# A change to a kernel

A Trainium2 kernel in Tile for eight cores. Each change is traced through the code before it is run; then its result is given, and at the end why.

## The reference

~~~python
import numpy as np
import jax
import jax.numpy as jnp
def _softmax(x, axis=-1):
    return jax.nn.softmax(x, axis=axis)
def _gelu(x):
    return jax.nn.gelu(x, approximate=True)
def _silu(x):
    return jax.nn.silu(x)
def _sigmoid(x):
    return jax.nn.sigmoid(x)
def _layernorm(x, axis=-1, eps=1e-05):
    m = jnp.mean(x, axis=axis, keepdims=True)
    v = jnp.var(x, axis=axis, keepdims=True)
    return (x - m) / jnp.sqrt(v + eps)
def _scatter_add(tgt, idx, src, axis=0):
    return tgt.at[idx].add(src)
def _segment_sum(src, seg, n):
    return jax.ops.segment_sum(src, seg, n)
kernel_name = 'mk_flamingo_gated_d1_seqx_r4_2f8323'
def setup_float32(seed: int=0):
    np.random.seed(seed)
    _w = jnp.asarray
    def _rec_inputs():
        import jax
        import jax.numpy as jnp
        _rk = jax.random.key(0)
        x = -7.109e-05 + 0.9999 * jax.random.normal(jax.random.fold_in(_rk, 1), (16, 128, 1024), jnp.float32)
        _lenS = 128 - jax.random.randint(jax.random.fold_in(_rk, 7), (16,), 0, max(1, 128 // 4) + 1, jnp.int32)
        _lenS2 = 128 - jax.random.randint(jax.random.fold_in(_rk, 8), (16,), 0, max(1, 128 // 4) + 1, jnp.int32)
        _ctx_4096P = jax.random.normal(jax.random.fold_in(_rk, 11), (16, 16, 1024), jnp.float32)
        _ctx_4096c = jax.random.dirichlet(jax.random.fold_in(_rk, 511), 0.3 * jnp.ones((16,), jnp.float32), (16, 128))
        _ctx_4096t = jnp.einsum('bsk,bkd->bsd', _ctx_4096c, _ctx_4096P)
        _ctx_4096t = _ctx_4096t * jax.lax.rsqrt(jnp.mean(jnp.square(_ctx_4096t)) + 1e-12) * 0.953939
        ctx_4096 = -2.6191e-05 + 0.999952 * (_ctx_4096t + 0.3 * jax.random.normal(jax.random.fold_in(_rk, 611), (16, 128, 1024), jnp.float32))
        _g = jax.random.normal(jax.random.fold_in(_rk, 9001), (2, 1), jnp.float32)
        _g = jnp.sign(_g) * jnp.maximum(jnp.abs(_g), 1.0) + (_g == 0) * 1.0
        g_xattn = _g[0]
        g_ffn = _g[1]
        return (x, ctx_4096, g_xattn, g_ffn)
    x, ctx_4096, g_xattn, g_ffn = _rec_inputs()
    def _L0_xattn_setup():
        import jax, jax.numpy as jnp
        import numpy as np
        TEXT_DIM = 1024
        FEATURE_DIM = 1024
        def _xavier_uniform(key, shape):
            fan_in, fan_out = (shape[1], shape[0])
            limit = float(np.sqrt(6.0 / (fan_in + fan_out)))
            return jax.random.uniform(key, shape, jnp.float32, -limit, limit)
        key = jax.random.key(0)
        k1, k2, k3, k4 = jax.random.split(key, 4)
        text = jax.random.normal(k1, (8, 512, TEXT_DIM), jnp.float32)
        features = jax.random.normal(k2, (8, 144, FEATURE_DIM), jnp.float32)
        Wq = _xavier_uniform(k3, (FEATURE_DIM, TEXT_DIM))
        bq = jnp.zeros((FEATURE_DIM,), jnp.float32)
        Wk = _xavier_uniform(k4, (FEATURE_DIM, FEATURE_DIM))
        bk = jnp.zeros((FEATURE_DIM,), jnp.float32)
        return {'text': text, 'features': features, 'Wq': Wq, 'bq': bq, 'Wk': Wk, 'bk': bk}
    _L0_xattn_all = _L0_xattn_setup()
    _L0_xattn_in = {k: v for k, v in _L0_xattn_all.items() if k in ('Wq', 'bq', 'Wk', 'bk')}
    del _L0_xattn_all
    def _L0_ffn_setup():
        import jax, jax.numpy as jnp
        import numpy as np
        IN_F = 1024
        OUT_F = 1024
        RANK = 8
        NUM_EXPERTS = 64
        TOP_K = 16
        ROUTER_DIM = 16
        ALPHA = 32
        SCALING = ALPHA / TOP_K
        BOTTLENECK = NUM_EXPERTS * RANK
        key = jax.random.key(0)
        ks = jax.random.split(key, 5)
        x = jax.random.normal(ks[0], (4, 1024, IN_F), dtype=jnp.float32)
        bound_a = float(np.sqrt(6.0 / IN_F))
        A_w = jax.random.uniform(ks[1], (BOTTLENECK, IN_F), jnp.float32, -bound_a, bound_a)
        B_w = jax.random.normal(ks[2], (OUT_F, BOTTLENECK), dtype=jnp.float32) * 0.02
        Wq_w = jax.random.normal(ks[3], (ROUTER_DIM, IN_F), dtype=jnp.float32) * 0.02
        keys = jax.random.normal(ks[4], (NUM_EXPERTS, ROUTER_DIM), dtype=jnp.float32) * 0.01
        return {'x': x, 'A_w': A_w, 'B_w': B_w, 'Wq_w': Wq_w, 'keys': keys}
    _L0_ffn_all = _L0_ffn_setup()
    _L0_ffn_in = {k: v for k, v in _L0_ffn_all.items() if k in ('A_w', 'B_w', 'Wq_w', 'keys')}
    del _L0_ffn_all
    return {'x': x, 'ctx_4096': ctx_4096, 'g_xattn': g_xattn, 'g_ffn': g_ffn, 'L0_xattn_Wq': _L0_xattn_in['Wq'], 'L0_xattn_bq': _L0_xattn_in['bq'], 'L0_xattn_Wk': _L0_xattn_in['Wk'], 'L0_xattn_bk': _L0_xattn_in['bk'], 'L0_ffn_A_w': _L0_ffn_in['A_w'], 'L0_ffn_B_w': _L0_ffn_in['B_w'], 'L0_ffn_Wq_w': _L0_ffn_in['Wq_w'], 'L0_ffn_keys': _L0_ffn_in['keys']}
def reference_float32(x, ctx_4096, g_xattn, g_ffn, L0_xattn_Wq, L0_xattn_bq, L0_xattn_Wk, L0_xattn_bk, L0_ffn_A_w, L0_ffn_B_w, L0_ffn_Wq_w, L0_ffn_keys):
    import jax
    import jax.numpy as jnp
    def _L0_xattn_ref(text, features, Wq, bq, Wk, bk):
        import jax, jax.numpy as jnp
        import numpy as np
        TEXT_DIM = 1024
        FEATURE_DIM = 1024
        def _xavier_uniform(key, shape):
            fan_in, fan_out = (shape[1], shape[0])
            limit = float(np.sqrt(6.0 / (fan_in + fan_out)))
            return jax.random.uniform(key, shape, jnp.float32, -limit, limit)
        Q = jnp.einsum('btx,dx->btd', text, Wq) + bq
        K = jnp.einsum('bpx,dx->bpd', features, Wk) + bk
        scale = 1.0 / jnp.sqrt(jnp.asarray(K.shape[-1], K.dtype))
        scores = jnp.einsum('btd,bpd->btp', Q, K) * scale
        attn = jax.nn.softmax(scores, axis=-1)
        attended = jnp.einsum('btp,bpd->btd', attn, features)
        return attended
    def _L0_ffn_ref(x, A_w, B_w, Wq_w, keys):
        import jax, jax.numpy as jnp
        import numpy as np
        IN_F = 1024
        OUT_F = 1024
        RANK = 8
        NUM_EXPERTS = 64
        TOP_K = 16
        ROUTER_DIM = 16
        ALPHA = 32
        SCALING = ALPHA / TOP_K
        BOTTLENECK = NUM_EXPERTS * RANK
        q = jnp.einsum('bsd,rd->bsr', x, Wq_w)
        scores = jnp.einsum('bsr,er->bse', q, keys)
        top_vals, top_idx = jax.lax.top_k(scores, TOP_K)
        top_w = jax.nn.softmax(top_vals, axis=-1)
        gate = jnp.sum(jax.nn.one_hot(top_idx, NUM_EXPERTS, dtype=top_w.dtype) * top_w[..., None], axis=-2)
        z = jnp.einsum('bsd,nd->bsn', x, A_w)
        z = z.reshape(*z.shape[:-1], NUM_EXPERTS, RANK)
        z_gated = (z * gate[..., None]).reshape(*z.shape[:-2], BOTTLENECK)
        out = jnp.einsum('bsn,on->bso', z_gated, B_w) * SCALING
        return out
    x = x + jnp.tanh(g_xattn[0]) * _L0_xattn_ref(_layernorm(x, axis=-1), ctx_4096, L0_xattn_Wq, L0_xattn_bq, L0_xattn_Wk, L0_xattn_bk)
    x = x + jnp.tanh(g_ffn[0]) * _L0_ffn_ref(_layernorm(x, axis=-1), L0_ffn_A_w, L0_ffn_B_w, L0_ffn_Wq_w, L0_ffn_keys)
    return x
_drawn_inputs = setup_float32
def setup_float32(seed=0):
    import zlib
    import numpy as np
    out = dict(_drawn_inputs(seed))
    spreads = {'L0_xattn_bq': (0.0, 0.52), 'L0_xattn_bk': (0.0, 0.8)}
    factors = {}
    for name, (base, spread) in spreads.items():
        noise = np.random.default_rng([zlib.crc32(name.encode()), seed]).standard_normal(out[name].shape)
        drawn = base * np.exp(spread * noise) if base else spread * noise
        out[name] = jnp.asarray(drawn.astype(out[name].dtype))
    for name, factor in factors.items():
        out[name] = (out[name] * factor).astype(out[name].dtype)
    return out
def setup_inputs():
    return {k: jnp.asarray(v).astype(jnp.bfloat16) for k, v in setup_float32(0).items()}
def reference(**inputs):
    out = reference_float32(**{k: v.astype(jnp.float32) for k, v in inputs.items()})
    return jax.tree.map(lambda v: v.astype(jnp.bfloat16), out)
~~~

## The kernel

This version passes the check below.

~~~python
import concourse.bass as bass
from concourse import mybir
from concourse.libnrt import (
    PhysicalAddress,
    get_dma_mask_from_physical,
    logical_to_physical_core_id,
)
from concourse.masks import make_identity
BF = mybir.dt.bfloat16
F32 = mybir.dt.float32
AF = mybir.ActivationFunctionType
OP = mybir.AluOpType
AX = mybir.AxisListType
EPS = 1e-5
NEG = -3.0e38
ALL8 = ("core_a", "core_b", "hbm")
def input_shard_spec():
    return {
        "x": (ALL8, None, None),
        "ctx_4096": (ALL8, None, None),
        "L0_xattn_Wq": (None, ("core_a", "core_b")),
        "L0_xattn_Wk": (None, "hbm"),
        "L0_ffn_A_w": (ALL8, None),
        "L0_ffn_B_w": (ALL8, None),
    }
def _to_rank0(arm):
    rank = arm.logical % 8
    me = int(arm) % 128
    dst = logical_to_physical_core_id(arm.logical - rank, arm.node_id_4, trn_type="TRN2")
    pa = PhysicalAddress.from_phys(dst)
    return rank, pa, get_dma_mask_from_physical(me, dst)
def kernel(tc, ins, outs):
    nc = tc.nc
    x, ctx = ins["x"], ins["ctx_4096"]
    Wq, Wk = ins["L0_xattn_Wq"], ins["L0_xattn_Wk"]
    bq = ins["L0_xattn_bq"]
    A, B = ins["L0_ffn_A_w"], ins["L0_ffn_B_w"]
    Wr, keys = ins["L0_ffn_Wq_w"], ins["L0_ffn_keys"]
    gx, gf = ins["g_xattn"], ins["g_ffn"]
    out = outs[0]
    GROUPS = [list(range(8))]
    PIECES = ((0, 0, 512), (0, 512, 512), (1, 0, 256), (1, 512, 512), (1, 256, 256))
    HEAD = ((1, 2, 1), (2, 5, 2), (5, 7, 1), (3, 4, 1), (7, 8, 1))
    PART = ((1, 3, 1), (4, 7, 1), (3, 8, 4))
    TAIL = ((1, 2, 1), (2, 5, 2), (5, 7, 1), (3, 8, 4))
    RUNS = [[range(*g) for g in gs] for gs in (HEAD, HEAD, PART, TAIL, PART)]
    with (
        tc.sbuf_pool(name="main", bufs=1) as sb,
        tc.sbuf_pool(name="work", bufs=2) as wk,
        tc.psum_pool(name="ps", bufs=4) as ps,
        tc.psum_pool(name="acc", bufs=1) as pacc,
    ):
        m_cols = (128, 128, 256)
        mall = [sb.tile([128, 8, 2 * n + n // 128], BF, name=f"mall{j}") for j, n in enumerate(m_cols)]
        wall_a = sb.tile([128, 8, 512], BF, name="wall_a")
        wall_b = sb.tile([128, 8, 512], BF, name="wall_b")
        gat = [
            [sb.tile([128, len(g), PIECES[p][2]], BF, name=f"gat{p}_{g[0]}") for g in RUNS[p]] for p in range(5)
        ]
        wq_sb = sb.tile([128, 8, 256], BF, name="wq_sb")
        wk_sb = [sb.tile([128, 8, 256], BF, name=f"wk_sb{c}") for c in range(2)]
        bq_sb = sb.tile([128, 8], BF, name="bq_sb")
        xs = [sb.tile([128, 1024], BF, name=f"xs{b}") for b in range(2)]
        cs = [sb.tile([128, 1024], BF, name=f"cs{b}") for b in range(2)]
        a_sb = sb.tile([64, 1024], BF, name="a_sb")
        b_sb = sb.tile([128, 512], BF, name="b_sb")
        wr_sb = sb.tile([16, 1024], BF, name="wr_sb")
        key_sb = sb.tile([64, 16], BF, name="key_sb")
        g_sb = sb.tile([128, 2], BF, name="g_sb")
        wq_v = Wq.rearrange("(p k) c -> p k c", k=8)
        wk_v = Wk.rearrange("(p k) c -> p k c", k=8)
        k_lo, k_hi = slice(0, 4), slice(4, 8)
        nc.sync.dma_start(wk_sb[0][:, k_lo, :], wk_v[:, k_lo, 0:256])
        nc.scalar.dma_start(wq_sb[:, k_lo, :], wq_v[:, k_lo, :])
        nc.sync.dma_start(wk_sb[0][:, k_hi, :], wk_v[:, k_hi, 0:256])
        nc.scalar.dma_start(wq_sb[:, k_hi, :], wq_v[:, k_hi, :])
        nc.scalar.dma_start(bq_sb[:], bq.rearrange("(p k) -> p k", k=8))
        nc.sync.dma_start(xs[0][:], x[0])
        nc.sync.dma_start(wk_sb[1][:, k_lo, :], wk_v[:, k_lo, 256:512])
        nc.sync.dma_start(wk_sb[1][:, k_hi, :], wk_v[:, k_hi, 256:512])
        nc.sync.dma_start(xs[1][:], x[1])
        nc.scalar.preload_act_table_set("natural_log_exp_and_others")
        nc.sync.dma_start(wr_sb[:], Wr[:, :])
        nc.sync.dma_start(key_sb[:], keys[:, :])
        nc.sync.dma_start(g_sb[:, 0:1], gx[:].partition_broadcast(128))
        nc.sync.dma_start(g_sb[:, 1:2], gf[:].partition_broadcast(128))
        warm = sb.tile([128, 512], BF, name="warm")
        nc.vector.memset(warm[:], 0.0)
        eps_t = sb.tile([128, 1], F32, name="eps_t")
        nc.vector.memset(eps_t[:], EPS)
        ident = sb.tile([128, 128], BF, name="ident")
        make_identity(nc, ident[:])
        x2p = [[pacc.tile([128, 512], F32, name=f"x2_{b}{h}") for h in range(2)] for b in range(2)]
        with tc.collective(
            replica_groups=GROUPS,
            shared_outs=[t[:] for t in (*mall, wall_a, wall_b, *(t for g in gat for t in g))],
            sems=25,
        ) as cc:
            s_m, s_wa, s_wb = cc.sems[0:3], cc.sems[3], cc.sems[4]
            s_g = [cc.sems[5:10], cc.sems[10:15], cc.sems[15:18], cc.sems[18:22], cc.sems[22:25]]
            def clear_banks():
                for i in range(7):
                    b, h = divmod(i % 4, 2)
                    nc.tensor.matmul(x2p[b][h][:], warm[:, 0:128], warm[:], start=True, stop=True)
            def keep_warm(n):
                pw = ps.tile([128, 512], F32, name="pw", tag="ps")
                for _ in range(n):
                    nc.tensor.matmul(pw[:], warm[:, 0:128], warm[:], start=True, stop=True)
            def m_acc(c, i):
                return x2p[0][0][:, i * 256 : (i + 1) * 256] if c == 0 else x2p[1][i][:, 0:256]
            def m_mm(c, k0, k1):
                for k in range(k0, k1):
                    for i in range(2):
                        nc.tensor.matmul(
                            m_acc(c, i), wq_sb[:, k, i * 128 : (i + 1) * 128], wk_sb[c][:, k, :],
                            start=False, stop=(k == 7), skip_group_check=True,
                        )
            def m_send(j, between=()):
                c, n = (0, 128) if j < 2 else (1, 256)
                c0 = 128 * j if j < 2 else 0
                mine = sb.tile([128, 2 * n + n // 128], BF, name=f"mine{j}")
                if c == 0:
                    nc.scalar.copy(
                        mine[:, 0:256].rearrange("p (i n) -> p i n", i=2),
                        x2p[0][0][:].rearrange("p (i n) -> p i n", i=2)[:, :, c0 : c0 + 128],
                    )
                else:
                    for i in range(2):
                        nc.scalar.copy(mine[:, i * 256 : (i + 1) * 256], m_acc(c, i))
                for f in between:
                    f()
                pu = ps.tile([128, 2], F32, name=f"pu{j}", tag="ps")
                for y in range(n // 128):
                    for k in range(8):
                        nc.tensor.matmul(
                            pu[:, y : y + 1], wk_sb[c][:, k, c0 + y * 128 : c0 + (y + 1) * 128], bq_sb[:, k : k + 1],
                            start=(k == 0), stop=(k == 7),
                        )
                nc.scalar.mul(mine[:, 2 * n : 2 * n + n // 128], pu[:, 0 : n // 128], 1.0 / 32)
                inc = cc.remote_dma_broadcast_einops(mall[j][:], mine[:], remote_sem=s_m[j], repeat="R p f -> S p R f")
                cc.wait_inc(s_m[j], inc, acquire=[mall[j][:]])
            xnT = sb.tile([128, 8, 2, 128], BF, name="xnT")
            rstd1 = [sb.tile([128, 1], F32, name=f"rstd1_{b}") for b in range(2)]
            h1 = [sb.tile([128, 1], F32, name=f"hl_{b}") for b in range(2)]
            st1 = [sb.tile([128, 2, 6], F32, name=f"st{b}") for b in range(2)]
            mv1 = [sb.tile([128, 2], F32, name=f"mv{b}") for b in range(2)]
            xn = [sb.tile([128, 1024], BF, name=f"xn{b}") for b in range(2)]
            def ln1_stats(b, h):
                nc.vector.bn_stats(st1[b][:, h, :], xs[b][:, h * 512 : (h + 1) * 512])
            def ln1_rstd(b):
                nc.vector.bn_aggr(mv1[b][:], st1[b][:].rearrange("p a b -> p (a b)"))
                ln = wk.tile([128, 1], F32, name="ln")
                nc.scalar.activation(ln[:], mv1[b][:, 1:2], AF.Ln, bias=eps_t[:])
                nc.scalar.activation(rstd1[b][:], ln[:], AF.Exp, scale=-0.5)
                nc.scalar.mul(h1[b][:], ln[:], 0.5)
            def ln1_xn(b):
                nc.vector.tensor_scalar(xn[b][:], xs[b][:], mv1[b][:, 0:1], rstd1[b][:], OP.subtract, OP.mult)
            def xn_trans(b):
                px = [ps.tile([128, 4, 128], BF, name=f"px{j}", tag="ps") for j in range(2)]
                for k in range(8):
                    nc.tensor.transpose(px[k // 4][:, k % 4, :], xn[b][:, k * 128 : (k + 1) * 128], ident[:])
                nc.vector.tensor_copy(xnT[:, 0:4, b, :], px[0][:])
                (nc.vector.tensor_copy if b else nc.scalar.copy)(xnT[:, 4:8, b, :], px[1][:])
            wm_a = sb.tile([128, 512], BF, name="wm_a")
            wm_b = sb.tile([128, 512], BF, name="wm_b")
            asum = sb.tile([64, 1], F32, name="asum")
            ac = sb.tile([64, 1024], BF, name="ac")
            def a_sum():
                nc.scalar.activation(ac[:], a_sb[:], AF.Identity, accum_out=asum[:])
            def a_center():
                nc.vector.tensor_scalar(asum[:], asum[:], 1.0 / 1024, None, OP.mult)
                nc.vector.tensor_scalar(ac[:], a_sb[:], asum[:], None, OP.subtract)
            def a_share():
                pa = ps.tile([128, 8, 64], BF, name="pa", tag="ps")
                for k in range(8):
                    nc.tensor.transpose(pa[:, k, :], ac[:, k * 128 : (k + 1) * 128], ident[:64, :64])
                nc.vector.tensor_copy(wm_a[:], pa[:].rearrange("p k n -> p (k n)"))
                inc = cc.remote_dma_broadcast_einops(wall_a[:], wm_a[:], remote_sem=s_wa, repeat="R p f -> S p R f")
                cc.wait_inc(s_wa, inc, acquire=[wall_a[:]])
            def b_share():
                pb = ps.tile([128, 4, 128], BF, name="pb", tag="ps")
                for k in range(4):
                    nc.tensor.transpose(pb[:, k, :], b_sb[:, k * 128 : (k + 1) * 128], ident[:])
                nc.scalar.mul(wm_b[:], pb[:].rearrange("p k n -> p (k n)"), tg[:, 1:2])
            def b_send():
                inc = cc.remote_dma_broadcast_einops(wall_b[:], wm_b[:], remote_sem=s_wb, repeat="R p f -> S p R f")
                cc.wait_inc(s_wb, inc, acquire=[wall_b[:]])
            gT = sb.tile([128, 8, 256], BF, name="gT")
            uf = [sb.tile([128, 2, n // 128], F32, name=f"uf{j}") for j, n in enumerate(m_cols)]
            flip = [0]
            T = [dict(), dict()]
            def g_tile(h, yy, b, act=None, bank=None, k0=0, k1=8):
                j, y2 = (yy, 0) if yy < 2 else (2, yy - 2)
                fresh = bank is not None
                if fresh:
                    c0 = 256 + h * 128
                    pg = x2p[1][bank][:, c0 : c0 + 128]
                elif k0:
                    pg = T[b]["pg", h, yy]
                else:
                    pg = ps.tile([128, 128], F32, name="pg", tag="ps")[:]
                T[b]["pg", h, yy] = pg
                for k in range(k0, k1):
                    ab, i = divmod(k, 2)
                    c0 = i * m_cols[j] + y2 * 128
                    nc.tensor.matmul(
                        pg, mall[j][:, ab * 2 + h, c0 : c0 + 128], xnT[:, k, b, :],
                        start=(k == 0 and not fresh), stop=(k == 7), skip_group_check=fresh,
                    )
                if k1 < 8:
                    return
                dst = gT[:, h * 4 + yy, b * 128 : (b + 1) * 128]
                flip[0] ^= 1
                if act is not None:
                    flip[0] = act
                if flip[0]:
                    nc.scalar.activation(dst, pg, AF.Identity, bias=uf[j][:, h, y2 : y2 + 1], scale=1.0 / 32)
                else:
                    nc.vector.tensor_scalar(dst, pg, 1.0 / 32, uf[j][:, h, y2 : y2 + 1], OP.mult, OP.add)
            cT = sb.tile([128, 8, 2, 128], BF, name="cT")
            def c_trans(b, j):
                pc = ps.tile([128, 4, 128], BF, name=f"pc{j}", tag="ps")
                for k in range(4):
                    c0 = (4 * j + k) * 128
                    nc.tensor.transpose(pc[:, k, :], cs[b][:, c0 : c0 + 128], ident[:])
                T[b]["pc"] = pc
                if not (b and j):
                    c_evac(b, j)
            def c_evac(b, j):
                (nc.scalar.copy if j else nc.vector.tensor_copy)(cT[:, 4 * j : 4 * j + 4, b, :], T[b]["pc"][:])
            tg = sb.tile([128, 2], F32, name="tg")
            tgr = [sb.tile([128, 1], F32, name=f"tgr{b}") for b in range(2)]
            def gates():
                neg1 = sb.tile([128, 2], F32, name="neg1")
                nc.gpsimd.memset(neg1[:], -1.0)
                nc.gpsimd.tensor_scalar(tg[:], g_sb[:], 40.0, None, OP.min)
                nc.scalar.activation(tg[:], tg[:], AF.Exp, scale=2.0)
                nc.gpsimd.tensor_scalar(tg[:], tg[:], 1.0, None, OP.add)
                nc.gpsimd.tensor_tensor(tg[:], tg[:], neg1[:], OP.pow)
                nc.gpsimd.tensor_scalar(tg[:], tg[:], -2.0, 1.0, OP.mult, OP.add)
                for b in range(2):
                    nc.gpsimd.tensor_scalar(tgr[b][:], tg[:, 0:1], rstd1[b][:], None, OP.mult)
                nc.gpsimd.tensor_scalar(tg[:, 1:2], tg[:, 1:2], 2.0, None, OP.mult)
            rsum = sb.tile([16, 1], F32, name="rsum")
            wrc = sb.tile([16, 1024], BF, name="wrc")
            keyT = sb.tile([16, 64], BF, name="keyT")
            wrT = sb.tile([128, 8, 64], BF, name="wrT")
            def router_sum():
                nc.scalar.activation(wrc[:], wr_sb[:], AF.Identity, accum_out=rsum[:])
            def router_weights():
                nc.gpsimd.tensor_scalar(rsum[:], rsum[:], 1.0 / 1024, None, OP.mult)
                nc.gpsimd.tensor_scalar(wrc[:], wr_sb[:], rsum[:], None, OP.subtract)
            def router_keys_mm():
                T[0]["pk"] = pk = ps.tile([16, 64], BF, name="pk", tag="ps")
                nc.tensor.transpose(pk[:], key_sb[:], ident[:64, :64])
            def router_keys():
                nc.vector.tensor_copy(keyT[:], T[0]["pk"][:])
            def router_weights_mm():
                pr = ps.tile([128, 8, 64], F32, name="pr", tag="ps")
                for k in range(8):
                    nc.tensor.matmul(pr[:, k, :], wrc[:, k * 128 : (k + 1) * 128], keyT[:], start=True, stop=True)
                nc.scalar.copy(wrT[:], pr[:])
            def scores(b):
                d = T[b]
                d["pS"] = pS = ps.tile([128, 128], F32, name="pS", tag="ps")
                for k in range(8):
                    nc.tensor.matmul(
                        pS[:], gT[:, k, b * 128 : (b + 1) * 128], cT[:, k, b, :], start=(k == 0), stop=(k == 7)
                    )
            def row_max(b):
                T[b]["nmx"] = nmx = wk.tile([128, 1], F32, name="nmx")
                nc.vector.reduce_max(nmx[:], T[b]["pS"][:], axis=AX.X, negate=True)
            def softmax(b):
                d = T[b]
                nmx = d["nmx"]
                P = wk.tile([128, 128], BF, name="P")
                rs = wk.tile([128, 1], F32, name="rs")
                nc.scalar.activation(P[:], d["pS"][:], AF.Exp, bias=nmx[:], accum_out=rs[:])
                ri = wk.tile([128, 1], F32, name="ri")
                nc.vector.reciprocal(ri[:], rs[:])
                d["Pn"] = Pn = [wk.tile([128, 128], BF, name=f"Pn{j}") for j in range(2)]
                for j in (1, 0):
                    nc.vector.tensor_scalar(Pn[j][:], P[:], ri[:], tg[:, 0:1] if j else tgr[b][:], OP.mult, OP.mult)
            def x_part(b, h, eng):
                copy = nc.scalar.copy if eng == "act" else nc.vector.tensor_copy
                copy(x2p[b][h][:], xs[b][:, h * 512 : (h + 1) * 512])
            def p_trans(b):
                d = T[b]
                d["PT"] = PT = [wk.tile([128, 128], BF, name=f"PT{j}") for j in range(2)]
                for j in (1, 0):
                    pT = ps.tile([128, 128], BF, name="pT", tag="ps")
                    nc.tensor.transpose(pT[:], d["Pn"][j][:], ident[:])
                    nc.vector.tensor_copy(PT[j][:], pT[:])
            def y_bank():
                T[1]["py"] = py = ps.tile([128, 512], F32, name="py", tag="ps")
                nc.tensor.matmul(py[:], warm[:, 0:128], warm[:], start=True, stop=True)
            def y_acc(b, h):
                bank = x2p[1][h] if not b else (x2p[0][0] if h else T[1]["py"])
                return bank[:].rearrange("p (k t) -> p k t", k=4)
            def xn_part(b, h):
                nc.scalar.copy(y_acc(b, h), xnT[:, h * 4 : h * 4 + 4, b, :])
            def y_mm(b, h):
                d = T[b]
                if not h:
                    d["yT"] = wk.tile([128, 8, 128], BF, name="yT")
                pt = y_acc(b, h)
                for k in range(4):
                    c0 = (h * 4 + k) * 128
                    nc.tensor.matmul(
                        pt[:, k, :], cs[b][:, c0 : c0 + 128], d["PT"][0][:],
                        start=False, stop=True, skip_group_check=True,
                    )
                nc.scalar.copy(d["yT"][:, h * 4 : h * 4 + 4, :], pt)
            def x2_mm(b):
                for h in range(2):
                    nc.tensor.matmul(
                        x2p[b][h][:], T[b]["PT"][1][:], cs[b][:, h * 512 : (h + 1) * 512],
                        start=False, stop=True, skip_group_check=True,
                    )
            def stats2(b):
                d = T[b]
                st2 = wk.tile([128, 2, 6], F32, name="st2")
                for h in range(2):
                    nc.vector.bn_stats(st2[:, h, :], x2p[b][h][:])
                mv2 = wk.tile([128, 2], F32, name="mv2")
                ln2 = wk.tile([128, 1], F32, name="ln2")
                d["f"] = f = wk.tile([128, 1], F32, name="f")
                nc.vector.bn_aggr(mv2[:], st2[:].rearrange("p a b -> p (a b)"))
                nc.scalar.activation(ln2[:], mv2[:, 1:2], AF.Ln, bias=eps_t[:])
                nc.scalar.activation(f[:], ln2[:], AF.Exp, scale=-0.5, bias=h1[b][:])
            def ctx_router():
                pC = ps.tile([128, 64], F32, name="pC", tag="ps")
                for k in range(8):
                    nc.tensor.matmul(pC[:], cT[:, k, 1, :], wrT[:, k, :], start=(k == 0), stop=(k == 7))
                T[1]["cr"] = cr = sb.tile([128, 64], BF, name="cr")
                nc.scalar.copy(cr[:], pC[:])
            def x_router():
                T[1]["pR"] = pR = ps.tile([128, 64], F32, name="pR", tag="ps")[:]
                for k in range(8):
                    nc.tensor.matmul(
                        pR, xnT[:, k, 1, :], wrT[:, k, :], start=(k == 0), stop=False
                    )
            def p_router():
                nc.tensor.matmul(
                    T[1]["pR"], T[1]["PT"][0][:], T[1]["cr"][:], start=False, stop=True
                )
            def router_mm(b):
                d = T[b]
                pR = ps.tile([128, 64], F32, name="pR", tag="ps")[:]
                d["pR"] = pR
                for k in range(8):
                    nc.tensor.matmul(pR, d["yT"][:, k, :], wrT[:, k, :], start=(k == 0), stop=(k == 7))
            def top16(b):
                d = T[b]
                pR = d["pR"]
                m8 = wk.tile([128, 2, 8], F32, name="m8")
                r2 = wk.tile([128, 64], F32, name="r2")
                d["r3"] = r3 = wk.tile([128, 64], F32, name="r3")
                d["rm"] = rm = wk.tile([128, 64], F32, name="rm")
                nc.vector.max(m8[:, 0, :], pR)
                nc.vector.match_replace(r2[:], m8[:, 0, :], pR, NEG)
                nc.vector.tensor_scalar(rm[:], pR, m8[:, 0, 0:1], None, OP.subtract)
                nc.vector.max(m8[:, 1, :], r2[:])
                nc.vector.match_replace(r3[:], m8[:, 1, :], r2[:], NEG)
            def zmm(b, j, k0, k1):
                d = T[b]
                if not k0:
                    d[f"pz{j}"] = ps.tile([128, 32, 8], F32, name=f"pz{j}", tag="ps")
                for k in range(k0, k1):
                    nc.tensor.matmul(
                        d[f"pz{j}"][:].rearrange("p e r -> p (e r)"),
                        d["yT"][:, k, :], wall_a[:, 4 * j : 4 * j + 4, k * 64 : (k + 1) * 64],
                        start=(k == 0), stop=(k == 7),
                    )
            def gate_exp(b):
                d = T[b]
                d["e"] = e = wk.tile([128, 64], F32, name="e")
                nc.scalar.activation(e[:], d["rm"][:], AF.Exp, scale=d["f"][:])
            def gate(b):
                d = T[b]
                ge = wk.tile([128, 64], F32, name="ge")
                gs = wk.tile([128, 1], F32, name="gs")
                nc.vector.scalar_tensor_tensor(ge[:], d["r3"][:], -1.0e38, d["e"][:], OP.is_lt, OP.mult, accum_out=gs[:])
                gi = wk.tile([128, 1], F32, name="gi")
                nc.vector.reciprocal(gi[:], gs[:])
                nc.vector.tensor_scalar(ge[:], ge[:], d["f"][:], None, OP.mult)
                d["zg"] = zg = [wk.tile([128, 32, 8], BF, name=f"zg{j}") for j in range(2)]
                d["gi"], d["ge"] = gi, ge
            def gate_z(b, j):
                d = T[b]
                nc.vector.scalar_tensor_tensor(
                    d["zg"][j][:], d[f"pz{j}"][:], d["gi"][:],
                    d["ge"][:, 32 * j : 32 * j + 32].unsqueeze(2).to_broadcast([128, 32, 8]), OP.mult, OP.mult,
                )
            def gate_trans(b, j):
                d = T[b]
                d[f"zT{j}"] = zT = wk.tile([128, 2, 128], BF, name=f"zT{j}")
                pq = ps.tile([128, 2, 128], BF, name="pq", tag="ps")
                zf = d["zg"][j][:].rearrange("p e r -> p (e r)")
                for k in range(2):
                    nc.tensor.transpose(pq[:, k, :], zf[:, k * 128 : (k + 1) * 128], ident[:])
                (nc.vector.tensor_copy if j else nc.scalar.copy)(zT[:], pq[:])
            def out_mm(p, k0=0, k1=4):
                b, c0, n = PIECES[p]
                for k in range(k0, k1):
                    nc.tensor.matmul(
                        x2p[b][c0 // 512][:, c0 % 512 : c0 % 512 + n], T[b][f"zT{k // 2}"][:, k % 2, :],
                        wall_b[:, c0 // 128 : (c0 + n) // 128, k * 128 : (k + 1) * 128],
                        start=False, stop=(k == 3), skip_group_check=True,
                    )
            res = [sb.tile([128, 1024], BF, name=f"res{b}") for b in range(2)]
            def send(p, eng):
                b, c0, n = PIECES[p]
                r = res[b][:, c0 : c0 + n]
                copy = nc.scalar.copy if eng == "act" else nc.vector.tensor_copy
                copy(r, x2p[b][c0 // 512][:, c0 % 512 : c0 % 512 + n])
                for arm in tc.SwitchCoreId([mybir.EngineType.Pool]):
                    rank, pa_, mask = _to_rank0(arm)
                    if rank:
                        g = next(i for i, run in enumerate(RUNS[p]) if rank in run)
                        cc.remote_dma(
                            gat[p][g][:, RUNS[p][g].index(rank), :], r, remote_sem=s_g[p][g],
                            pid=pa_.pnc, routing_id=pa_.rid, dma_engine_mask=mask,
                        )
                    else:
                        for run, sem, t in zip(RUNS[p], s_g[p], gat[p]):
                            total = 0
                            for q in run:
                                src = logical_to_physical_core_id(arm.logical + q, arm.node_id_4, trn_type="TRN2")
                                total += bin(get_dma_mask_from_physical(src, int(arm) % 128)).count("1")
                            cc.wait_inc(sem, total, acquire=[t[:]])
            ov = out.rearrange("(r b) t d -> b t r d", b=2)
            def store_own(b, c0, n):
                (nc.scalar if b else nc.sync).dma_start(out[b][:, c0 : c0 + n], res[b][:, c0 : c0 + n])
            def store(p):
                b, c0, n = PIECES[p]
                for run, t in zip(RUNS[p], gat[p]):
                    nc.sync.dma_start(
                        ov[b, :, run[0] : run[-1] + 1 : run.step, c0 : c0 + n], t[:],
                        cond=(pid == 0), bounds_check="skip_entire_dma",
                    )
            L0 = ((0, 0), (1, 0), (0, 1), (1, 1))
            L1 = ((0, 2), (1, 2), (0, 3), (1, 3))
            with tc.manual_schedule():
                clear_banks()
                m_mm(0, 0, 8)
                ln1_stats(0, 0)
                ln1_stats(0, 1)
                m_send(0)
                m_send(1)
                nc.gpsimd.memset(a_sb[0:1, 0:1], 0.0)
                nc.sync.dma_start(a_sb[:], A[:, :])
                pid = nc.sync.partition_id()
                ln1_rstd(0)
                m_mm(1, 0, 8)
                ln1_xn(0)
                ln1_stats(1, 0)
                m_send(2, [lambda: xn_trans(0)])
                for b in range(2):
                    nc.gpsimd.memset(cs[b][0:1, 0:1], 0.0)
                    nc.sync.dma_start(cs[b][:], ctx[b])
                nc.gpsimd.memset(b_sb[0:1, 0:1], 0.0)
                nc.sync.dma_start(b_sb[:], B[:, :])
                nc.vector.tensor_copy(uf[0][:], mall[0][:, 0:2, 256:257])
                ln1_stats(1, 1)
                ln1_rstd(1)
                g_tile(*L0[0], 0, 0, None, 0, 4)
                g_tile(*L0[1], 0, 1, None, 0, 4)
                g_tile(*L0[0], 0, 0, None, 4, 8)
                nc.vector.tensor_copy(uf[1][:], mall[1][:, 0:2, 256:257])
                ln1_xn(1)
                g_tile(*L0[1], 0, 1, None, 4, 8)
                a_sum()
                g_tile(*L0[2], 0, 0)
                g_tile(*L0[3], 0, 1, None, 0, 4)
                xn_trans(1)
                g_tile(*L0[3], 0, 1, None, 4, 8)
                router_keys_mm()
                router_keys()
                a_center()
                gates()
                g_tile(*L0[0], 1, 0, 0)
                router_sum()
                xn_part(0, 0)
                router_weights()
                g_tile(*L0[1], 1, 0, 1)
                a_share()
                nc.vector.tensor_copy(uf[2][:], mall[2][:, 0:2, 512:514])
                x_part(0, 0, "dve")
                g_tile(*L1[0], 0, 0)
                xn_part(0, 1)
                g_tile(*L1[1], 0, 1)
                x_part(0, 1, "dve")
                g_tile(*L1[2], 0, 1)
                g_tile(*L1[3], 0, 0)
                c_trans(0, 0)
                c_trans(0, 1)
                b_share()
                b_send()
                g_tile(*L0[2], 1, 0, None, 0, 4)
                scores(0)
                row_max(0)
                g_tile(*L0[2], 1, 0, None, 4, 8)
                softmax(0)
                g_tile(*L0[3], 1, 1)
                router_weights_mm()
                g_tile(*L1[0], 1, 1)
                p_trans(0)
                c_trans(1, 0)
                x2_mm(0)
                y_mm(0, 0)
                y_mm(0, 1)
                stats2(0)
                g_tile(*L1[1], 1, 0)
                c_trans(1, 1)
                router_mm(0)
                top16(0)
                nc.vector.memset(x2p[1][1][:, 384:512], 0.0)
                zmm(0, 0, 0, 8)
                zmm(0, 1, 0, 8)
                gate_exp(0)
                c_evac(1, 1)
                x_part(1, 0, "act")
                gate(0)
                gate_z(0, 0)
                gate_z(0, 1)
                g_tile(*L1[2], 1, 1)
                g_tile(*L1[3], 1, 1, 1)
                gate_trans(0, 0)
                gate_trans(0, 1)
                x_part(1, 1, "act")
                scores(1)
                row_max(1)
                y_bank()
                softmax(1)
                xn_part(1, 0)
                ctx_router()
                out_mm(0)
                send(0, "act")
                store_own(0, 0, 512)
                store(0)
                xn_part(1, 1)
                p_trans(1)
                out_mm(1, 0, 1)
                x2_mm(1)
                y_mm(1, 0)
                x_router()
                p_router()
                y_mm(1, 1)
                stats2(1)
                out_mm(1, 1, 4)
                zmm(1, 0, 0, 8)
                top16(1)
                gate_exp(1)
                send(1, "act")
                store_own(0, 512, 512)
                store(1)
                gate(1)
                gate_z(1, 0)
                zmm(1, 1, 0, 8)
                gate_trans(1, 0)
                gate_z(1, 1)
                gate_trans(1, 1)
                out_mm(2, 0, 2)
                out_mm(4, 0, 2)
                out_mm(2, 2, 4)
                send(2, "act")
                store_own(1, 0, 256)
                out_mm(3)
                send(3, "act")
                store_own(1, 512, 512)
                out_mm(4, 2, 4)
                send(4, "dve")
                store_own(1, 256, 256)
                store(2)
                store(3)
                store(4)
~~~

## The check

Each version is built for the chip and then run in the instruction-level simulator with its race detector on. The run must end, and the outputs must be finite and agree with the reference within bounds. A version can fail by a data race, a semaphore race, a deadlock, NaN or inf, wrong values, a read of memory that it has not written, or a refusal by the build. The simulator fills memory that was never written with NaN and refuses most reads of bytes that still belong to an earlier tile. Tile gives a tile its slot at its first write; tiles of one tag take their slots in the order in which the code first writes them, while other ready work may be reordered; a deadlock over slots is found when the kernel is built.

## Change 1, to the kernel above

~~~diff
--- before.py
+++ after.py
@@ -80,10 +80,6 @@
         nc.sync.dma_start(wk_sb[1][:, k_hi, :], wk_v[:, k_hi, 256:512])
         nc.sync.dma_start(xs[1][:], x[1])
         nc.scalar.preload_act_table_set("natural_log_exp_and_others")
-        nc.sync.dma_start(wr_sb[:], Wr[:, :])
-        nc.sync.dma_start(key_sb[:], keys[:, :])
-        nc.sync.dma_start(g_sb[:, 0:1], gx[:].partition_broadcast(128))
-        nc.sync.dma_start(g_sb[:, 1:2], gf[:].partition_broadcast(128))
         warm = sb.tile([128, 512], BF, name="warm")
         nc.vector.memset(warm[:], 0.0)
         eps_t = sb.tile([128, 1], F32, name="eps_t")
@@ -448,7 +444,12 @@
                 ln1_stats(0, 1)
                 m_send(0)
                 m_send(1)
-                nc.gpsimd.memset(a_sb[0:1, 0:1], 0.0)
+                for t in (wr_sb, key_sb, g_sb, a_sb):
+                    nc.gpsimd.memset(t[0:1, 0:2], 0.0)
+                nc.sync.dma_start(wr_sb[:], Wr[:, :])
+                nc.sync.dma_start(key_sb[:], keys[:, :])
+                nc.sync.dma_start(g_sb[:, 0:1], gx[:].partition_broadcast(128))
+                nc.sync.dma_start(g_sb[:, 1:2], gf[:].partition_broadcast(128))
                 nc.sync.dma_start(a_sb[:], A[:, :])
                 pid = nc.sync.partition_id()
                 ln1_rstd(0)
@@ -464,17 +465,17 @@
                 nc.vector.tensor_copy(uf[0][:], mall[0][:, 0:2, 256:257])
                 ln1_stats(1, 1)
                 ln1_rstd(1)
-                g_tile(*L0[0], 0, 0, None, 0, 4)
-                g_tile(*L0[1], 0, 1, None, 0, 4)
-                g_tile(*L0[0], 0, 0, None, 4, 8)
                 nc.vector.tensor_copy(uf[1][:], mall[1][:, 0:2, 256:257])
                 ln1_xn(1)
-                g_tile(*L0[1], 0, 1, None, 4, 8)
+                g_tile(*L0[0], 0, 0, 1, 0, 4)
+                g_tile(*L0[1], 0, 1, 0, 0, 4)
+                g_tile(*L0[0], 0, 0, 1, 4, 8)
+                g_tile(*L0[1], 0, 1, 0, 4, 8)
+                g_tile(*L0[2], 0, 0, 1)
                 a_sum()
-                g_tile(*L0[2], 0, 0)
-                g_tile(*L0[3], 0, 1, None, 0, 4)
+                g_tile(*L0[3], 0, 1, 0, 0, 4)
                 xn_trans(1)
-                g_tile(*L0[3], 0, 1, None, 4, 8)
+                g_tile(*L0[3], 0, 1, 1, 4, 8)
                 router_keys_mm()
                 router_keys()
                 a_center()
@@ -484,6 +485,7 @@
                 xn_part(0, 0)
                 router_weights()
                 g_tile(*L0[1], 1, 0, 1)
+                g_tile(*L0[2], 1, 0)
                 a_share()
                 nc.vector.tensor_copy(uf[2][:], mall[2][:, 0:2, 512:514])
                 x_part(0, 0, "dve")
@@ -497,35 +499,35 @@
                 c_trans(0, 1)
                 b_share()
                 b_send()
-                g_tile(*L0[2], 1, 0, None, 0, 4)
+                g_tile(*L0[3], 1, 0, None, 0, 4)
                 scores(0)
                 row_max(0)
-                g_tile(*L0[2], 1, 0, None, 4, 8)
+                g_tile(*L0[3], 1, 0, None, 4, 8)
                 softmax(0)
-                g_tile(*L0[3], 1, 1)
+                g_tile(*L1[0], 1, 1)
                 router_weights_mm()
-                g_tile(*L1[0], 1, 1)
+                c_trans(1, 0)
                 p_trans(0)
-                c_trans(1, 0)
+                g_tile(*L1[1], 1, 0, None, 0, 4)
                 x2_mm(0)
                 y_mm(0, 0)
                 y_mm(0, 1)
                 stats2(0)
-                g_tile(*L1[1], 1, 0)
-                c_trans(1, 1)
+                g_tile(*L1[1], 1, 0, None, 4, 8)
+                g_tile(*L1[2], 1, 1)
                 router_mm(0)
                 top16(0)
                 nc.vector.memset(x2p[1][1][:, 384:512], 0.0)
                 zmm(0, 0, 0, 8)
                 zmm(0, 1, 0, 8)
                 gate_exp(0)
-                c_evac(1, 1)
                 x_part(1, 0, "act")
                 gate(0)
                 gate_z(0, 0)
                 gate_z(0, 1)
-                g_tile(*L1[2], 1, 1)
                 g_tile(*L1[3], 1, 1, 1)
+                c_trans(1, 1)
+                c_evac(1, 1)
                 gate_trans(0, 0)
                 gate_trans(0, 1)
                 x_part(1, 1, "act")
~~~

### Trace

1. The diff, hunk by hunk.
 - Hunk 1 removes four early `nc.sync.dma_start` calls into `wr_sb`, `key_sb` and both columns of `g_sb`.
 - Hunk 2 replaces the one-element memset of `a_sb` by Pool memsets of `t[0:1, 0:2]` for `wr_sb, key_sb, g_sb, a_sb`, and issues the four loads after them, ahead of the `A` load.
 - Hunk 3 moves the `uf[1]` copy and `ln1_xn(1)` earlier, moves the b=0 `L0[2]` ahead of `a_sum()` and changes the positional arguments of the b=0 `L0` tiles. It touches tag "ps", `x2p[1][*]`, `gT` and `flip`.
 - Hunk 4 adds `g_tile(*L0[2], 1, 0)` before `a_share()`.
 - Hunk 5 shifts the b=1 tiles `L0[3]` to `L1[2]`, swaps `c_trans(1, 0)` with `p_trans(0)`, splits `L1[1]` in two, and moves `c_trans(1, 1)` and `c_evac(1, 1)` after `L1[3]`. It touches tag "ps", `cT` and `gT`.

2. Hunks 1 and 2. Does any read of the four tiles come before its load? `key_sb` is first read in `router_keys_mm()`, `g_sb` in `gates()`, and `wr_sb` in `router_sum()` and `router_weights()`, all later in the schedule. The memsets cover partition 0, elements 0 and 1, inside [16,1024], [64,16], [128,2] and [64,1024]. Each DMA overwrites those bytes: `g_sb[:, 0:1]` and `g_sb[:, 1:2]` together cover both columns. The memset-to-DMA order is a tracked write-after-write. Pool may write SBUF. The loads wait on Pool memsets, and no Pool instruction ahead of those memsets reads any of these tiles. This closes.

3. Hunk 3, `uf[1]` and `ln1_xn(1)`. `uf[1]` reads `mall[1][:, 0:2, 256:257]`, filled under the `cc.wait_inc(s_m[1], ...)` of `m_send(1)`, which is earlier. `ln1_xn(1)` needs `mv1[1]` and `rstd1[1]`, written by `ln1_rstd(1)` just above it. This closes.

4. Hunk 3, the arguments. The signature is `def g_tile(h, yy, b, act=None, bank=None, k0=0, k1=8)`. `*L0[i]` fills `h, yy`, so the next numbers are `b`, `act`, `bank`, `k0`, `k1`. The old call `g_tile(*L0[0], 0, 0, None, 0, 4)` means b=0, act=0, bank=None. The new calls bind as follows:
 - `g_tile(*L0[0], 0, 0, 1, 0, 4)`: b=0, act=0, bank=1, k 0..3.
 - `g_tile(*L0[1], 0, 1, 0, 0, 4)`: b=0, act=1, bank=0, k 0..3.
 - the same two calls with k 4..7.
 - `g_tile(*L0[2], 0, 0, 1)`: b=0, act=0, bank=1, k 0..7.
 - `g_tile(*L0[3], 0, 1, 0, 0, 4)`: b=0, act=1, bank=0, k 0..3.
 - `g_tile(*L0[3], 0, 1, 1, 4, 8)`: b=0, act=1, bank=1, k 4..7.
 So the b=0 `L0` tiles no longer use tag "ps"; `fresh = bank is not None` is true for each of them.

5. Where do they accumulate? `c0 = 256 + h * 128` and `pg = x2p[1][bank][:, c0 : c0 + 128]`. With `L0 = ((0, 0), (1, 0), (0, 1), (1, 1))`:
 - `L0[0]`, h=0: `x2p[1][1][:, 256:384]`.
 - `L0[1]`, h=1: `x2p[1][0][:, 384:512]`.
 - `L0[2]`, h=0: `x2p[1][1][:, 256:384]`.
 - `L0[3]`, h=1, first half: `x2p[1][0][:, 384:512]`.
 - `L0[3]`, second half: `x2p[1][1][:, 384:512]`.
 Are the columns clear for their first users? `clear_banks()` runs i=0..6 with `start=True` and zero operands, so all four banks hold zero with their bits set. `m_mm(1, ...)` uses only columns 0:256 of `x2p[1][i]`. So `L0[0]` and `L0[1]` add onto zero and are right.

6. Does `L0[2]` start clean? The matmul has `start=(k == 0 and not fresh)`, which is False for every k. The Trainium skill's PSUM page says that a matmul without the first flag adds where the bit is set, and that VectorE and ScalarE accesses do not change the bits. Between `L0[0]`'s evacuation, a read, and `L0[2]`'s k=0 there is no write to `x2p[1][1][:, 256:384]`: no memset, no `start=True` matmul. `x2p[1][1]` is next written whole by `xn_part(0, 1)`, after `L1[0]` for b=0. So `L0[2]` adds its eight products onto the finished `L0[0]` sum, and `gT[:, 1, 0:128]` receives (L0[0] + L0[2])/32 plus its bias. The suspicion stands: this is a wrong value.

7. `L0[3]` for b=0. Its k 0..3 products go onto the finished `L0[1]` sum in bank 0. The second call recomputes `pg` because `if fresh:` is tested before `elif k0:`, so `T[b]["pg", h, yy]` is replaced by bank 1, columns 384:512. Those columns are zero there, so k 4..7 give half a sum, and the evacuation reads only that half. `gT[:, 5, 0:128]` lacks k 0..3 altogether.

8. Carry-over to b=1. `g_tile(*L0[0], 1, 0, 0)` uses `x2p[1][0][:, 256:384]`, still zero, so it is right. `g_tile(*L0[1], 1, 0, 1)` uses `x2p[1][1][:, 384:512]`, which now holds the half sum of `L0[3]` for b=0; it adds onto that. `gT[:, 4, 128:256]` is wrong as well.

9. Does this surface first as a race or a bank conflict? PE writes, ACT and DVE evacuations and later copies touch `x2p[1][0]` and `x2p[1][1]` as declared tiles, and same-bank pairs from two engines are serialized by the dependency tracking. Every accumulation goes onto written, finite bytes, so there is no NaN and no unwritten read.

10. Hunk 4. `g_tile(*L0[2], 1, 0)` has b=1, act=0, bank=None: a "ps" tile with `start` at k=0. It needs `xnT[:, :, 1, :]` from `xn_trans(1)` and `uf[1]`, both earlier. This closes.

11. Hunk 5, coverage. b=1 tiles in order: `L0[0]`, `L0[1]`, `L0[2]`, `L0[3]`, `L1[0]`, `L1[1]`, `L1[2]`, `L1[3]`; all eight precede `scores(1)`. The split `L1[1]` has bank=None, so its second half finds the same `pg`. `L1[3]` uses `x2p[1][1][:, 384:512]` after the DVE memset to 0.0, so it is clean.

12. Hunk 5, slots of "ps" (four). Held at once:
 - `pg` L1[1] is held across `x2_mm(0)` and `y_mm`, which allocate nothing there.
 - The sequence is then `pg` L1[2], `pR`, `pz0`, `pz1`, `pc`, `pq`, `pq`.
 - `pz1` takes the slot freed by L1[1], `pc` that of L1[2], and the first `pq` that of `pR`, free after `top16(0)`. The second `pq` follows `pz0`, free after `gate_z(0, 0)`.
 - ACT does the L1[2] evacuation before `gate_exp(0)`, and `c_evac(1, 1)` after L1[3], whose memset follows `top16(0)` on DVE.
 No wait points backwards, so no deadlock appears. `cT[:, 4:8, 1, :]` is complete before `scores(1)` and `ctx_router()`.

13. Do the errors reach the output above tolerance? `scores(0)` sums over all eight blocks of `gT`; two of them, 1 and 5, are wrong for batch 0, and block 4 for batch 1. Each wrong block carries an error of the size of its own content, so softmax, the attended values and `x2` all shift. The gate draw has magnitude at least 1, so tanh is at least about 0.76 in size and does not hide the shift. The exact bounds are not printed, but an error of this size is not rounding.

14. Weighing. The faults in steps 6, 7 and 8 are certain on every schedule, since they follow from the positional `bank` argument and from `start=False` onto used columns. No build refusal, race, deadlock or NaN was found ahead of them. The forecast is a run that ends with finite but wrong values.

Verdict before the run: it gives wrong values (chance of passing: 4 in 100).

### Result

The version gave wrong values.

~~~text
AssertionError: relative error 5.697660e-02 > 2e-2
assert 0.05697660294628143 < 0.02
~~~

## Trying a fix

Steps 6, 7 and 8 found this fault: the sums spoiled there make the relative error of 5.697660e-02 against 2e-2. `L0[2]` and both halves of `L0[3]` for b=0 need one freshly started accumulator each; no unused upper quarter of `x2p[1]` is spare.

~~~diff
--- before.py
+++ after.py
@@ -472,9 +472,9 @@
                 g_tile(*L0[0], 0, 0, 1, 4, 8)
                 g_tile(*L0[1], 0, 1, 0, 4, 8)
-                g_tile(*L0[2], 0, 0, 1)
+                g_tile(*L0[2], 0, 0)
                 a_sum()
-                g_tile(*L0[3], 0, 1, 0, 0, 4)
+                g_tile(*L0[3], 0, 1, None, 0, 4)
                 xn_trans(1)
-                g_tile(*L0[3], 0, 1, 1, 4, 8)
+                g_tile(*L0[3], 0, 1, None, 4, 8)
                 router_keys_mm()
                 router_keys()
~~~

Both tiles now start at k=0 in a "ps" tile, and the halves of `L0[3]` share it. `L0[0]` and `L0[1]` keep their zeroed quarters, disjoint from the two used for b=1. New slot use is two `pg` tiles beside `px0` and `px1`, four in all, each evacuated on its own engine without a backward wait. The untested later reordering of hunk 5 is the remaining, small risk. Chance of passing: 91 in 100.

The patched version passed the check.

The patch takes back the three positional `bank` uses together, so the run places the fault in them as a group; that each of them is wrong follows from the code in steps 6 and 7. Hunks 1, 2, 4 and 5 and the rest of hunk 3 pass together with the patch; the patched version was not run on a chip. The patch cures the fault and gives up only the bank placement of `L0[2]` and `L0[3]` for b=0. Zeroing the reused columns before each new user, with one bank for both halves of `L0[3]`, is another place to mend (not run). No hunk was tested alone.

## Why change 1 failed

The deciding rule is on the Trainium skill's PSUM page: a matmul without the first flag adds where the bit is set. Before the change every b=0 tile left `bank` at `None` and started its own "ps" tile at k=0; the b=1 `L0[0]` and `L0[1]` had zeroed columns to themselves, and `L1[3]` had its memset. A chip would compute the same wrong sums (not run).

The trace in hindsight. The outcome was reached by the right cause. Step 4 decided it, by binding the positional arguments; steps 5 to 8 follow the columns, and their indices recount as written.

Step 13 estimated the size of the error without printed bounds; the result settles that it is above the bound. The closings of steps 2, 3, 10 and 11 and the absence of a deadlock in step 12 are supported by the patched version, which keeps those lines. It also keeps `L0[0]` and `L0[1]` for b=0 in the `x2p[1]` banks, which bears out step 5's finding that these two add onto zero and are right.

To carry over. When calls with positional arguments are rewritten, bind each one to the signature. Where an argument selects a bank accumulated with `start=False`, check who last wrote those columns and whether a later half finds the same bank.
